# A change to a kernel

A Trainium2 kernel in raw Bass. Each change is traced through the code before it is run; then its result is given, and at the end why.

## The inputs

The reference program's inputs, by name, type and shape:

~~~text
x: float32 [1, 1024, 128]
cond_1024: float32 [1, 128]
ctx_1024: float32 [1, 6404, 128]
L0_xcond_q_mu: float32 [1, 1, 128]
L0_xcond_q_logsig: float32 [1, 1, 128]
L0_xcond_lnkv_g: float32 [128]
L0_xcond_lnkv_b: float32 [128]
L0_xcond_lnq_g: float32 [128]
L0_xcond_lnq_b: float32 [128]
L0_xcond_lnm_g: float32 [128]
L0_xcond_lnm_b: float32 [128]
L0_xcond_lnp_g: float32 [128]
L0_xcond_lnp_b: float32 [128]
L0_xcond_wk: float32 [128, 128]
L0_xcond_bk: float32 [128]
L0_xcond_wv: float32 [128, 128]
L0_xcond_bv: float32 [128]
L0_xcond_wq: float32 [128, 128]
L0_xcond_bq: float32 [128]
L0_xcond_wu: float32 [128, 128]
L0_xcond_bu: float32 [128]
L0_xcond_w1: float32 [128, 128]
L0_xcond_b1: float32 [128]
L0_xcond_w2: float32 [128, 128]
L0_xcond_b2: float32 [128]
L0_ffn_ln1_w: float32 [128]
L0_ffn_ln1_b: float32 [128]
L0_ffn_q_w: float32 [128, 128]
L0_ffn_q_b: float32 [128]
L0_ffn_k_w: float32 [128, 128]
L0_ffn_k_b: float32 [128]
L0_ffn_v_w: float32 [128, 128]
L0_ffn_v_b: float32 [128]
L0_ffn_o_w: float32 [128, 128]
L0_ffn_o_b: float32 [128]
L0_ffn_ln2_w: float32 [128]
L0_ffn_ln2_b: float32 [128]
L0_ffn_router_w: float32 [128, 16]
L0_ffn_fc1_w: float32 [16, 128, 512]
L0_ffn_fc1_b: float32 [16, 512]
L0_ffn_fc2_w: float32 [16, 512, 128]
L0_ffn_fc2_b: float32 [16, 128]
L1_xcond_ln1_w: float32 [128]
L1_xcond_ln1_b: float32 [128]
L1_xcond_ln2_w: float32 [128]
L1_xcond_ln2_b: float32 [128]
L1_xcond_Wq: float32 [1024, 128]
L1_xcond_Wkv: float32 [2048, 128]
L1_xcond_Wo: float32 [128, 1024]
L1_ffn_rW1: float32 [128, 256]
L1_ffn_rb1: float32 [256]
L1_ffn_rW2: float32 [256, 4]
L1_ffn_rb2: float32 [4]
L1_ffn_We1: float32 [4, 128, 512]
L1_ffn_be1: float32 [4, 512]
L1_ffn_We2: float32 [4, 512, 128]
L1_ffn_be2: float32 [4, 128]
~~~

## The kernel

This version passes the check below. Parts that the changes do not touch are left out, as marked.

~~~python
import concourse.bass as bass
from concourse import mybir
from contextlib import ExitStack
F32 = mybir.dt.float32
F32R = mybir.dt.float32r
BF16 = mybir.dt.bfloat16
U32 = mybir.dt.uint32
ALU = mybir.AluOpType
ACT = mybir.ActivationFunctionType
AX = mybir.AxisListType.X
ds = bass.ds
P = 128
D = 128
TOKENS = 1024
TT = TOKENS // P
# ... lines 16 to 26 left out
GROUP = 4
NG = H0 // GROUP
# ... lines 29 to 67 left out
class Core:
    def __init__(self, nc, ctx):
        self.nc, self.ctx, self.signals, self.names = nc, ctx, {}, 0
        self.ps = ctx.enter_context(nc.psum_tensor("banks", [P, 8, 512], F32))
# ... lines 72 to 87 left out
def load_constants(k, A):
    loaded, made = k.sig("constants_loaded"), k.sig("constants_made")
    with k.nc.Block() as block:
# ... lines 91 to 98 left out
        def _(pool):
            pool.memset(k.ident[:], 0.0).then_inc(made.sem, 1)
# ... lines 101 to 103 left out
            pool.affine_select(out=k.ident[:], in_=k.ident[:], compare_op=ALU.not_equal, fill=1.0, base=0,
# ... lines 105 to 108 left out
def layernorm_rows(k, src, dst, gain=None, shift=None):
    step, rooted = k.sig("norm_step"), k.sig("norm_rooted")
    over = [P, TT, D]
    with k.nc.Block() as block:
        @block.vector
        def _(v):
# ... lines 115 to 126 left out
            if gain is not None:
                step.link(v, v.tensor_tensor(dst, dst, shift.unsqueeze(1).to_broadcast(over), ALU.add))
# ... lines 129 to 135 left out
def transpose_rows(k, src, dst, gain=None, shift=None):
    turned, kept = k.sig("turned"), k.sig("turned_kept")
    with k.nc.Block() as block:
        @block.tensor
        def _(pe):
            for t in range(TT):
                pe.transpose(k.ps[:, t // 4, t % 4 * P:(t % 4 + 1) * P], src[:, t, :],
                             k.ident[:]).then_inc(turned.sem, 1)
        @block.vector
        def _(v):
            v.wait_ge(turned.sem, turned.at(4))
            if gain is None:
                v.tensor_copy(dst[:, 0:512], k.ps[:, 0, :]).then_inc(kept.sem, 1)
            else:
                v.tensor_scalar(dst[:, 0:512], k.ps[:, 0, :], gain, shift, ALU.mult, ALU.add).then_inc(kept.sem, 1)
        @block.scalar
        def _(act):
            act.wait_ge(turned.sem, turned.at(TT))
            if gain is None:
                act.activation(dst[:, 512:1024], k.ps[:, 1, :], ACT.Copy).then_inc(kept.sem, 1)
            else:
                act.activation(dst[:, 512:1024], k.ps[:, 1, :], ACT.Identity, bias=shift,
                               scale=gain).then_inc(kept.sem, 1)
    turned.total += TT
    kept.total += 2
# ... lines 161 to 193 left out
def load_context(k, A, rows, rest):
# ... lines 195 to 197 left out
    with k.nc.Block() as block:
# ... lines 199 to 205 left out
        def _(v):
            def shift(n):
                _, parts, a, tiles = pieces[n]
                v.wait_ge(rooted.sem, rooted.at(n + 1))
                v.scalar_tensor_tensor(out=k.shift[0:parts, a:a + tiles], in0=k.moments[0:parts, a:a + tiles, 0],
                                       scalar=-1.0, in1=k.stat[0:parts, 2, a:a + tiles], op0=ALU.mult,
                                       op1=ALU.mult).then_inc(shifted.sem, 1)
            for n, (piece, parts, a, tiles) in enumerate(pieces):
# ... lines 214 to 222 left out
                if n:
                    shift(n - 1)
            shift(len(pieces) - 1)
# ... lines 226 to 232 left out
        def _(act):
            for n, (piece, parts, a, tiles) in enumerate(pieces):
                act.wait_ge(shifted.sem, shifted.at(n + 1))
                for t in range(tiles):
                    last = act.activation(piece[:, t, :], piece[:, t, :], ACT.Identity,
                                          bias=k.shift[0:parts, a + t:a + t + 1],
# ... lines 239 to 243 left out
def slot_keys_values(k, rows, rest, k_high, k_low, values):
# ... lines 245 to 250 left out
    with ExitStack() as ctx:
        staged = k.sb("staged_rows", [P, 2, PREP, D], ctx=ctx)
        inputs = k.sb("slot_inputs", [P, 2, W], ctx=ctx)
        turned = k.ps[:, 0:2, :].rearrange("p b c -> p (b c)")
# ... lines 255 to 258 left out
        with nc.Block() as block:
# ... lines 260 to 263 left out
            def stage_and_keep(act, i, r, tiles, parts):
# ... lines 265 to 271 left out
                act.activation(k.zT[:, ds(at, width(tiles, parts))], turned[:, 0:width(tiles, parts)],
# ... lines 273 to 282 left out
            def turn(pe, i, r, tiles, parts):
# ... lines 284 to 287 left out
                for t in range(tiles):
                    last = pe.transpose(turned[:, t * P:t * P + parts], staged[0:parts, r, t, :],
                                        k.ident[0:parts, 0:parts])
# ... lines 291 to 305 left out
            def take_input(v, i, r, tiles, parts):
# ... lines 307 to 309 left out
                v.tensor_scalar(inputs[:, r, 0:width(tiles, parts)], turned[:, 0:width(tiles, parts)],
# ... lines 311 to 531 left out
def slot_attention(k, A, whole=True):
    with ExitStack() as ctx:
# ... lines 534 to 545 left out
        turned = k.sb("slots_turned", [P, TOKENS], ctx=ctx)
# ... lines 547 to 566 left out
        def take_queries(v, half, bank):
            cols = slice(half * 512, (half + 1) * 512)
            split_columns(k, v, bank, k.col("L0_xcond_bq"), 1.0, turned[:, cols], q_high[:, cols], q_low[:, cols])
# ... lines 570 to 581 left out
        for _ in range(ITERATIONS):
# ... lines 583 to 586 left out
            slot_normalise(k, total, vsum, turned, inverse)
            project_rows(k, turned, k.square("L0_xcond_wu"), take_update)
            layernorm_rows(k, slots[:], normed[:])
            transpose_rows(k, normed, turned, k.col("L0_xcond_lnm_g"), k.col("L0_xcond_lnm_b"))
            gelu_columns(k, k.square("L0_xcond_w1"), turned, k.col("L0_xcond_b1"), total,
                         add_to_slots("L0_xcond_b2", "cond_1024"))
            project_rows(k, total, k.square("L0_xcond_w2"), take_sum)
            layernorm_rows(k, normed[:], slots[:], gain=k.row("L0_xcond_lnp_g"), shift=k.row("L0_xcond_lnp_b"))
# ... lines 595 to 598 left out
def causal_attention(k, xaT, values, context, sent):
    nc = k.nc
    parts = nc.dram_tensor("query_key_parts", [4, P, TOKENS], F32, kind="Internal").ap()
    S = {name: k.sig("causal_" + name) for name in (
        "parted", "loaded_even", "loaded_odd", "cleared", "fill", "peak", "peaked", "negated", "turned", "shift", "score", "expd",
        "added", "kept", "back", "inverted", "context", "grouped")}
    LOADED, LOADS = ("loaded_even", "loaded_odd"), 6 * 16
    def inc(name, instruction):
        instruction.then_inc(S[name].sem, 1)
    def wait(engine, name, n):
        if n > 0:
            engine.wait_ge(S[name].sem, S[name].at(n))
    zeroed, keys_cleared = k.sig("experts_zeroed"), k.sig("causal_keys_cleared")
    with ExitStack() as ctx:
        zeros = k.sb("expert_zeros", [P, E0 * CAP * D // P], ctx=ctx)
        queries = [k.sb("queries", [P, GROUP, TOKENS], F32R, ctx=ctx) for _ in range(2)]
        keys = [k.sb("keys", [P, GROUP, TOKENS], F32R, ctx=ctx) for _ in range(2)]
        with ExitStack() as inner:
            whole = k.sb("split_whole", [P, TOKENS], ctx=inner)
            split = k.sb("split_parts", [P, 4, TOKENS], F32R, ctx=inner)
            for n, (w, b, scale) in enumerate((("L0_ffn_q_w", "L0_ffn_q_b", float(HD0) ** -0.5),
                                               ("L0_ffn_k_w", "L0_ffn_k_b", 1.0))):
                def take(v, half, bank):
                    cols = slice(half * 512, (half + 1) * 512)
                    split_columns(k, v, bank, k.col(b), scale, whole[:, cols], split[:, 2 * n, cols],
                                  split[:, 2 * n + 1, cols])
                project_columns(k, k.square(w), xaT, take)
            with nc.Block() as block:
                @block.sync
                def _(sp):
                    sp.dma_start(parts.rearrange("n p t -> p n t"), split[:].bitcast(F32)).then_inc(S["parted"].sem, 16)
                    sp.wait_ge(S["parted"].sem, 16)
                @block.gpsimd
                def _(pool):
                    for tile in keys:
                        pool.memset(tile[:].bitcast(F32), 0.0).then_inc(keys_cleared.sem, 1)
                    pool.wait_ge(keys_cleared.sem, 2)
                    for tile in keys:
                        pool.memset(tile[64:65].bitcast(F32), 1.0).then_inc(keys_cleared.sem, 1)
                    pool.wait_ge(keys_cleared.sem, 4)
                @block.vector
                def _(v):
                    inc("cleared", v.memset(zeros[:], 0.0))
                    for tile in queries:
                        inc("cleared", v.memset(tile[:].bitcast(F32), 0.0))
                    wait(v, "cleared", 3)
            S["cleared"].total += 3
        probs = k.sb("causal_probs", [P, 2, GROUP, TOKENS], ctx=ctx)
        value = k.sb("causal_value", [P, TT, 2, GROUP * 32], ctx=ctx)
        peaks = k.sb("causal_peaks", [P, GROUP, 64 + TT], ctx=ctx)
        out_sb = k.sb("causal_out", [P, TOKENS], ctx=ctx)
        inverse = k.sb("causal_inverse", [P, TT, GROUP], ctx=ctx)
        mask = k.sb("causal_mask", [P, 2, P], BF16, ctx=ctx)
        ident = k.sb("identity_short", [P, P], BF16, ctx=ctx)
        whole_mask = k.sb("whole_mask", [P, 2, P], ctx=ctx)
        piece_peaks = k.sb("causal_piece_peaks", [P, GROUP, TT, 2], ctx=ctx)
        spread = k.ps[:, 0:4, :]
        turned = k.ps[:, 4:6, :]
        out = k.ps[:, 6:8, :]
        with nc.Block() as block:
            @block.gpsimd
            def _(pool):
                pool.memset(whole_mask[:], 0.0).then_inc(S["cleared"].sem, 1)
                wait(pool, "cleared", 1)
                for n, sign in enumerate((1, -1)):
                    pool.affine_select(out=whole_mask[:, n, :], in_=whole_mask[:, n, :], compare_op=ALU.is_ge,
                                       fill=NEG, base=0, pattern=[[-sign, P]],
                                       channel_multiplier=sign).then_inc(S["cleared"].sem, 1)
                wait(pool, "cleared", 3)
                pool.tensor_copy(mask[:], whole_mask[:]).then_inc(S["cleared"].sem, 1)
                pool.tensor_copy(ident[:], k.ident[:]).then_inc(S["cleared"].sem, 1)
                pool.memset(peaks[:], 0.0).then_inc(S["cleared"].sem, 1)
                pool.memset(piece_peaks[:], NEG).then_inc(S["cleared"].sem, 1)
                wait(pool, "cleared", 7)
        S["cleared"].total += 7
        def pieces(a, b):
            return [(x, min(b, (x // 512 + 1) * 512)) for x in [a] + [c for c in (512,) if a < c < b]]
        for_peaks = [(h, t, a, b) for h in range(GROUP) for t in range(TT) for a, b in pieces(0, (t + 1) * P)]
        for_probs = [(j, h, a, b) for j in range(TT) for h in range(GROUP) for a, b in pieces(0, TOKENS - j * P)]
        NP = len(for_peaks)
# ... lines 679 to 685 stand in the diff
            for tile, order in ((queries[r], (0, 1, 0)), (keys[r], (2, 2, 3))):
                for n, part in enumerate(order):
                    sp.dma_start(tile[n * HD0:(n + 1) * HD0].bitcast(F32), parts[part, g * 32:(g + 1) * 32, :]
                                 .rearrange("(h r) t -> r h t", r=HD0)) \
                      .then_inc(S[LOADED[r]].sem, 16)
        def fill(pe, g, n):
            h, t, a, b = for_peaks[n]
            r = g % 2
            if n == 0:
                wait(pe, LOADED[r], LOADS * (g // 2 + 1))
            wait(pe, "peak", NP * g + n - 1)
            diagonal = b == (t + 1) * P
            last = pe.matmul(spread[:, n % 2, 0:b - a], queries[r][:, h, t * P:(t + 1) * P], keys[r][:, h, a:b],
                             start=True, stop=not diagonal)
            if diagonal:
                last = pe.matmul(spread[:, n % 2, b - a - P:b - a], ident[:], mask[:, 0, :], start=False, stop=True)
            inc("fill", last)
        def turn_peaks(pe, g, h):
            wait(pe, "negated", GROUP * g + h + 1)
            if h:
                wait(pe, "shift", GROUP * g + h)
            else:
                wait(pe, "context", g - 1)
            for t in range(TT):
                last = pe.transpose(turned[0:65, t // 4, t % 4 * P:(t % 4 + 1) * P], peaks[:, h, t:t + 65], k.ident[:])
            inc("turned", last)
        def score(pe, g, n):
            j, h, a, b = for_probs[n]
            r = g % 2
            if n == 0:
                wait(pe, "shift", GROUP * (g + 1))
            wait(pe, "expd", NP * g + n - 1)
            last = pe.matmul(spread[:, 2 + n % 2, 0:b - a], keys[r][:, h, j * P:(j + 1) * P],
                             queries[r][:, h, j * P + a:j * P + b], start=True, stop=a > 0)
            if a == 0:
                last = pe.matmul(spread[:, 2 + n % 2, 0:P], ident[:], mask[:, 1, :], start=False, stop=True)
            inc("score", last)
        def add(pe, g, j):
            wait(pe, "expd", NP * g + until[j + 1])
            if j == 0:
                wait(pe, "kept", g)
                wait(pe, "grouped", g + 1)
            for a, b in pieces(j * P, TOKENS):
                for h in range(GROUP):
                    last = pe.matmul(out[32 * h:32 * h + 32, a // 512, a % 512:(b - 1) % 512 + 1],
                                     value[:, j, g % 2, 32 * h:32 * h + 32], probs[:, j % 2, h, a - j * P:b - j * P],
                                     start=j == 0, stop=j == (3 if a < 512 else TT - 1))
            inc("added", last)
        def tensor_group(pe, g):
            after = None if g == NG - 1 else 0 if g is None else g + 1
            behind = 0 if g is None else BEHIND
# ... lines 737 to 744 stand in the diff
                    if m > PER_HEAD and m % PER_HEAD == 3:
                        turn_peaks(pe, after, m // PER_HEAD - 1)
            if g is not None:
# ... lines 748 to 762 stand in the diff
                                        turned[64:65], ACT.Copy))
        def scalar_group(act, g):
            after = None if g == NG - 1 else 0 if g is None else g + 1
            behind = 0 if g is None else BEHIND
            for n in range(NP + behind):
                if g is not None and n < NP:
                    j, h, a, b = for_probs[n]
                    wait(act, "score", NP * g + n + 1)
                    if h == 0 and a == 0:
                        wait(act, "added", TT * g + max(j - 1, 0))
                    inc("expd", act.activation(probs[:, j % 2, h, a:b], spread[:, 2 + n % 2, 0:b - a], ACT.Exp))
                m = n - behind - 2
                if after is not None and m > PER_HEAD and m % PER_HEAD == 3:
                    shift(act, after, m // PER_HEAD - 1)
            if after is not None:
                shift(act, after, GROUP - 1)
            if g is not None:
                wait(act, "added", TT * (g + 1))
                wait(act, "back", g)
                inc("kept", act.activation(out_sb[:].rearrange("p (b c) -> p b c", b=2), out, ACT.Copy))
        def vector_group(v, g):
            after = None if g == NG - 1 else 0 if g is None else g + 1
            if after is not None:
                for n, (h, t, a, b) in enumerate(for_peaks):
                    wait(v, "fill", NP * after + n + 1)
                    inc("peak", v.reduce_max(piece_peaks[:, h, t, a // 512:a // 512 + 1], spread[:, n % 2, 0:b - a],
                                             axis=AX))
                    if b == TOKENS:
                        wait(v, "peak", NP * after + n + 1)
                        wait(v, "turned", GROUP * after)
                        inc("peaked", v.reduce_max(peaks[:, h, 64:64 + TT], piece_peaks[:, h], axis=AX))
                        wait(v, "peaked", GROUP * after + h + 1)
                        inc("negated", v.tensor_scalar(peaks[:, h, 64:64 + TT], peaks[:, h, 64:64 + TT], -1.0, None,
                                                       ALU.mult))
            if g is not None:
                wait(v, "back", g + 1)
                rows = turned.rearrange("p b (t h c) -> p (b t) h c", t=4, h=GROUP)
                inc("inverted", v.reciprocal(inverse[:], rows[:, :, :, HD0]))
                wait(v, "inverted", g + 1)
                inc("context", v.tensor_tensor(
                    context[:, :, g * GROUP * HD0:(g + 1) * GROUP * HD0].rearrange("p t (h c) -> p t h c", h=GROUP),
                    rows[:, :, :, 0:HD0], inverse[:].unsqueeze(3).to_broadcast([P, TT, GROUP, HD0]), ALU.mult))
        def pool_group(pool, g):
            if g is not None:
                wait(pool, "added", TT * (g - 1))
                inc("grouped", pool.tensor_copy(value[:, :, g % 2, :], values[:, :, g * GROUP * 32:(g + 1) * GROUP * 32]))
        def groups(engine, part):
            for g in (None,) + tuple(range(NG)):
                part(engine, g)
        with nc.Block() as block:
            @block.sync
            def _(sp):
                load(sp, 0)
                sp.dma_start(sent[0:E0 * CAP, :].rearrange("(p r) d -> p (r d)", p=P), zeros[:]).then_inc(zeroed.sem, 16)
                for g in range(1, NG):
                    load(sp, g)
                sp.wait_ge(zeroed.sem, 16)
            @block.tensor
            def _(pe):
                groups(pe, tensor_group)
            @block.scalar
            def _(act):
                groups(act, scalar_group)
            @block.vector
            def _(v):
                groups(v, vector_group)
            @block.gpsimd
            def _(pool):
                groups(pool, pool_group)
def route(k, xt, xtT, router, weights, scatter, gather):
    nc = k.nc
    with ExitStack() as ctx:
        sb = lambda name, shape, dtype=F32: k.sb(name, shape, dtype, ctx=ctx)
        logits = sb("logits", [P, TT, E0])
        best = sb("best", [P, TT, 8])
        place = sb("best_place", [P, TT, 8], U32)
        placef = sb("best_placef", [P, TT, 2])
        probs = sb("router_probs", [P, TT, E0])
        total = sb("router_total", [P, TT, 1])
        chosen = sb("chosen", [P, TT, 2 * E0])
        before = sb("chosen_before", [P, TT + 1, 2 * E0])
        location = sb("location", [P, TT, 2 * E0])
        product = sb("route_product", [P, TT, 2 * E0])
        kept = sb("kept", [P, TT, 2])
# ... lines 847 to 901 left out
        with nc.Block() as block:
# ... lines 903 to 909 left out
            def _(v):
# ... lines 911 to 920 left out
                keep(k, v, v.reduce_sum(kept[:], both(chosen), axis=AX))
# ... lines 922 to 932 left out
                keep(k, v, v.tensor_tensor(slot[:], slot[:], kept[:], ALU.mult))
                keep(k, v, v.tensor_copy(gather[:], slot[:]))
                keep(k, v, v.tensor_scalar(kept[:], kept[:], -1.0, 1.0, ALU.mult, ALU.add))
                keep(k, v, v.tensor_tensor(spare[:], spare[:], kept[:], ALU.mult))
# ... lines 937 to 939 left out
def sixteen_experts(k, A, xt, weights, scatter, gather, sent, back):
# ... lines 941 to 943 left out
    S = {name: k.sig("expert_" + name) for name in (
        "sent", "rows", "biases", "bias_scaled", "turned", "input", "up", "gelu", "down", "scaled", "stored", "back")}
    LOADED = [k.sig(f"expert_loaded_{r}") for r in range(RING)]
    with ExitStack() as ctx:
# ... lines 948 to 988 left out
        def turn_rows(pe):
            pe.wait_ge(S["rows"].sem, 16 * E0)
            for e in range(E0):
                pe.transpose(k.ps[:, e // 4, e % 4 * P:(e % 4 + 1) * P], rows[:, e, :], k.ident[:]) \
                  .then_inc(S["turned"].sem, 1)
            pe.wait_ge(S["input"].sem, S["input"].at(4))
        def keep_turned(copy, engine, banks):
            for b in banks:
                engine.wait_ge(S["turned"].sem, S["turned"].at(4 * b + 4))
# ... lines 998 to 1033 left out
        with nc.Block() as block:
# ... lines 1035 to 1056 left out
            def _(pool):
# ... lines 1058 to 1063 left out
                for t in range(TT):
                    for n in range(2):
                        pool.indirect_dma_start(
                            out=back[:, t, n, :], out_offset=None, in_=got,
                            in_offset=bass.IndirectOffsetOnAxis(ap=gather[:, t, n:n + 1], axis=0)) \
                            .then_inc(S["back"].sem, 16)
                pool.wait_ge(S["back"].sem, 2 * TT * 16)
def causal_layer(k, A):
    with ExitStack() as outer:
# ... lines 1073 to 1075 left out
        turned = k.sb("hidden_turned", [P, TOKENS], ctx=outer)
        layernorm_rows(k, k.x[:], hidden[:])
        layernorm_rows(k, hidden[:], normed[:])
        transpose_rows(k, normed, turned, k.col("L0_ffn_ln1_w"), k.col("L0_ffn_ln1_b"))
        with ExitStack() as ctx:
            values = k.sb("values_by_head", [P, TT, H0 * 32], ctx=ctx)
            context = k.sb("attention_context", [P, TT, D], ctx=ctx)
# ... lines 1083 to 1092 left out
            project_rows(k, turned, k.square("L0_ffn_v_w"), take_values)
            causal_attention(k, turned, values, context, sent)
            transpose_rows(k, context, turned)
# ... lines 1096 to 1098 left out
        project_rows(k, turned, k.square("L0_ffn_o_w"), take_output)
        layernorm_rows(k, hidden[:], normed[:], gain=k.row("L0_ffn_ln2_w"), shift=k.row("L0_ffn_ln2_b"))
        transpose_rows(k, normed, turned)
        with ExitStack() as ctx:
# ... lines 1103 to 1106 left out
            back = k.sb("experts_back", [P, TT, 2, D], ctx=ctx)
# ... lines 1108 to 1113 left out
            route(k, normed, turned, router, weights, scatter, gather)
            sixteen_experts(k, A, normed, weights, scatter, gather, sent, back)
            with k.nc.Block() as block:
                @block.vector
                def _(v):
                    over = [P, TT, D]
                    keep(k, v, v.tensor_tensor(k.x[:], k.x[:], hidden[:], ALU.add))
                    for n in range(2):
                        keep(k, v, v.tensor_tensor(normed[:], back[:, :, n, :],
                                                   weights[:, :, n:n + 1].to_broadcast(over), ALU.mult))
                        keep(k, v, v.tensor_tensor(k.x[:], k.x[:], normed[:], ALU.add))
def dense_experts(k, A):
# ... lines 1126 to 1128 left out
    with ExitStack() as ctx:
# ... lines 1130 to 1210 left out
        with nc.Block() as block:
            @block.tensor
            def _(pe):
                for t in range(TT):
                    pe.transpose(k.ps[0:E1, t // 4, t % 4 * P:(t % 4 + 1) * P], probs[:, t, :],
                                 k.ident[:]).then_inc(S["down"].sem, 1)
# ... lines 1217 to 1288 left out
def perceiver_attention(k, A, rows):
# ... lines 1290 to 1298 left out
    with ExitStack() as ctx:
# ... lines 1300 to 1346 left out
        def inc(name, instruction, n=1):
            instruction.then_inc(S[name].sem, n)
        def wait(engine, name, value):
            if not isinstance(value, int) or value > 0:
                engine.wait_ge(S[name].sem, value)
# ... lines 1352 to 1555 left out
        def tensor_between(pe, pair, h, hp, g, gp, after, weights):
# ... lines 1557 to 1562 left out
            if g is not None:
                wait(pe, "peaked", S["peaked"].at(2) + g * 2)
                for t in range(TT):
                    last = pe.transpose(fills[0:65, t // 4, t % 4 * P:(t % 4 + 1) * P], peak[:, t:t + 65], k.ident[:])
                inc("shifted", last)
            if after:
# ... lines 1569 to 1590 left out
        def scalar_between(act, next_pair, h, hp, g, gp, after):
# ... lines 1592 to 1602 left out
            if after:
                scalar_queries(act, g + 1, hp_of(gp))
        def vector_between(v, h, hp, g, gp, after):
# ... lines 1606 to 1621 left out
            if after:
# ... lines 1623 to 1663 left out
        with nc.Block() as block:
            @block.sync
            def _(sp):
                def part(sp, pair, h, hp, g, gp, after, before):
# ... lines 1668 to 1679 left out
                    if after:
# ... lines 1681 to 1686 left out
            def _(pool):
                def part(pool, pair, h, hp, g, gp, after, before):
# ... lines 1689 to 1701 left out
            def _(pe):
                def part(pe, pair, h, hp, g, gp, after, before):
# ... lines 1704 to 1710 left out
                    tensor_between(pe, pair, h, hp, g, gp, after, weights)
# ... lines 1712 to 1716 left out
            def _(act):
                def part(act, pair, h, hp, g, gp, after, before):
# ... lines 1719 to 1721 left out
                    scalar_between(act, 0 if h is None else pair + 1, h, hp, g, gp, after)
                run(act, part)
            @block.vector
            def _(v):
                def part(v, pair, h, hp, g, gp, after, before):
# ... lines 1727 to 1729 left out
                    vector_between(v, h, hp, g, gp, after)
# ... lines 1731 to 1738 left out
def build(nc, A, out, stages=(1, 2, 3, 4)):
    with ExitStack() as ctx:
# ... lines 1741 to 1744 left out
        k.ident = k.sb("identity", [P, P])
# ... lines 1746 to 1750 left out
        k.shift = k.sb("row_shift", [P, CT + 1])
# ... lines 1752 to 1808 left out
~~~

## The check

Each version is built for the chip and then run in the instruction-level simulator with its race detector on. The run must end, and the outputs must be finite and agree with the reference within bounds. A version can fail by a data race, a semaphore race, a deadlock, NaN or inf, wrong values, a read of memory that it has not written, or a refusal by the build. The simulator fills memory that was never written with NaN and refuses most reads of bytes that still belong to an earlier tile.

## Change 1, to the kernel above

~~~diff
--- before.py
+++ after.py
@@ -679,7 +679,7 @@
         assert len(for_probs) == NP
         PER_HEAD = NP // GROUP
         until = [sum(piece[0] < j for piece in for_probs) for j in range(TT + 1)]
-        BEHIND = 8
+        BEHIND = 2
         def load(sp, g):
             r = g % 2
             wait(sp, "score", NP * (g - 1))
@@ -737,8 +737,10 @@
             for n in range(NP + behind):
                 if g is not None and n < NP:
                     score(pe, g, n)
-                if g is not None and n + 1 in [u + 4 for u in until[1:TT]]:
+                if g is not None and n + 1 - 4 in until[1:TT]:
                     add(pe, g, until.index(n + 1 - 4) - 1)
+                if g and n == BEHIND + 1:
+                    turn_back(pe, g - 1)
                 m = n - behind
                 if after is not None and m >= 0:
                     fill(pe, after, m)
@@ -748,15 +750,16 @@
                 add(pe, g, TT - 1)
             if after is not None:
                 turn_peaks(pe, after, GROUP - 1)
-            if g is not None:
-                wait(pe, "kept", g + 1)
-                if after is not None:
-                    wait(pe, "shift", GROUP * (after + 1))
-                wait(pe, "context", g)
-                for t in range(TT):
-                    last = pe.transpose(turned[:, t // 4, t % 4 * P:(t % 4 + 1) * P], out_sb[:, t * P:(t + 1) * P],
-                                        k.ident[:])
-                inc("back", last)
+            if g is not None and after is None:
+                turn_back(pe, g)
+        def turn_back(pe, g):
+            wait(pe, "kept", g + 1)
+            wait(pe, "shift", GROUP * min(g + 2, NG))
+            wait(pe, "context", g)
+            for t in range(TT):
+                last = pe.transpose(turned[:, t // 4, t % 4 * P:(t % 4 + 1) * P], out_sb[:, t * P:(t + 1) * P],
+                                    k.ident[:])
+            inc("back", last)
         def shift(act, g, h):
             wait(act, "turned", GROUP * g + h + 1)
             inc("shift", act.activation(queries[g % 2][64:65, h, :].rearrange("p (b c) -> p b c", b=2),
~~~

### Trace

Step 1. The hunks in order.
- Hunk 1: `BEHIND` goes from 8 to 2. It sets the lag of `fill` behind `score`, and appears in `tensor_group` and `scalar_group`.
- Hunk 2: the condition for `add` is rewritten. `turn_back(pe, g - 1)` is new in the loop at `n == BEHIND + 1` when `g` is 1 or more. It writes `turned` (banks 4, 5), reads `out_sb`, waits on `kept`, `shift` and `context`, and increments `back`.
- Hunk 3: the inline transposes at the end of a group go. `turn_back` is defined, and is called at the end only when `after is None`.

Step 2. Constants. `parts[part, g * 32:(g + 1) * 32]` split as `(h r)` with GROUP = 4 gives HD0 = 8. With D = 128 that makes H0 = 16 and NG = 4. `for_peaks` has per head t = 0..3 with one piece and t = 4..7 with two, so 12, and NP = 48. `for_probs` has 8 pieces for each of j = 0..3 and 4 for each of j = 4..7: also 48. `until` = 0, 8, 16, 24, 32, 36, 40, 44, 48, and PER_HEAD = 12.

Step 3. The condition for `add`. `n + 1 - 4 in until[1:TT]` holds at n = 11, 19, 27, 35, 39, 43, 47, the same set as before. The loop now runs to n = 49; n = 48 and 49 give 45 and 46, neither in the list. `add` for j = 7 follows the loop. Same calls.

Step 4. Do all `turn_peaks` and `shift` calls still occur? On the tensor engine m = n - 2 reaches 47, so m = 15, 27, 39 come at n = 17, 29, 41, and head 3 after the loop. On the scalar engine m = n - 4 reaches 45, so heads 0, 1, 2 come at n = 19, 31, 43. Each scalar `shift` follows `exp` n = 19, 31, 43, whose scores are issued after the matching `turn_peaks`. Counts are intact. For g None, behind is 0 and nothing moves.

Step 5. Could the moved `turn_back` deadlock with the vector engine? Vector after peaks of group g waits `back` for g - 1, now issued in tensor group g at n = 3. Ahead of it stand scores 0..3 and, at n = 2, `fill(g+1, 0)`. That fill waits `peak` >= 48(g+1) - 1. Vector has already made 48(g+1) increments before its wait on `back`. At n = 3 the printed order is score, `turn_back`, fill 1. Fill 2 needs 48(g+1) + 1, which vector makes after `context` of g - 1, and by then `back` is issued. With g = 1: fill 0 needs 95, vector holds 96. With g = 3 there are no fills. No cycle here.

Step 6. The waits of `turn_back(g - 1)` in group g. `kept` >= g: scalar makes it at the end of its group g - 1, after `added` >= 8g and `back` >= g - 1. `added` 8g was issued at the end of tensor group g - 1; `back` g - 1 came from `turn_back(g - 2)` at n = 3 of group g - 1. `shift` >= 4·min(g + 1, 4) is 8, 12, 16 for g = 1, 2, 3. Scalar has made 4(g + 1) by the end of its group g - 1, and `score` n = 0 already waits for that. `context` >= g - 1 comes from an earlier turn. Score 3 waits for `expd` 48g + 2, from exps that need scores 0 and 1 and `added` 8g. All reachable.

Step 7. Final call: `turn_back(pe, 3)` waits `kept` 4, `shift` 16 and `context` 3. `kept` 4 needs `added` 32 and `back` 3, the latter from `turn_back(2)` at n = 3. `context` 3 follows `back` 3. Four `back` increments in all, and vector's last wait is for 4.

Step 8. Is `turned` overwritten while someone reads it? `turn_back(g - 1)` waits until all 4(g + 1) shifts have read banks 4 and 5. The next writer is `turn_peaks(after = g + 1, h = 0)` at n = 17, which waits `context` >= g, so vector has finished reading the result of g - 1. Numbers: group 1 waits for `context` 1, group 2 for 2. In group 0 that wait is for 0 and skipped, but `score` n = 0 waited for shift 4, so the previous shifts are done. Heads 1..3 wait `shift`. After head 3, the next `turn_back` waits for all shifts again. Bank exclusivity holds too.

Step 9. `out_sb` and banks 6, 7. `kept` of g writes `out_sb` only after `back` >= g, so the transposes of g - 1 have read it. The first `add` of group g waits `kept` >= g, so `out` is not restarted under scalar's read. At n = 3 of group g no `add` of that group is issued (first at n = 11). The transposes touch banks 4 and 5, hence no bits of the accumulation in 6 and 7; the Trainium skill's page on PSUM limits their clearing to the bank written.

Step 10. `inverse`: the reciprocal of group g waits `back` g + 1, whose `turn_back(g)` waited `context` >= g, so the previous multiply has finished reading. For g = 3 that is `context` 3. Ordered without leaning on program order.

Step 11. `spread` banks. Fill n waits for peak index n - 2, score n for exp index n - 2; neither depends on `BEHIND`. Fill uses banks 0, 1 and score 2, 3. A smaller lag cannot join them.

Step 12. `queries` and `keys`. `load(sp, g)` waits for 48(g - 1) scores. Fill of group 2 now starts at n = 2 of group 1 instead of n = 8. It waits `LOADED[0]` for 192; load 2 needs 48 scores, finished with group 0, so the tensor engine only stalls. Load 3 needs 96 scores, all issued before group 2. Its wait takes the full sum of six DMAs. Row 64 of `queries` for head h is written only after fill, peak, negate and transpose of that head, a chain not tied to the lag; the scores of the older group were read by exps before it.

Step 13. `peaks`. Vector rewrites it only after `turned` >= 4·after, i.e. after all four heads of the group before are transposed. `probs` waits on `added` are unchanged: j = 0 takes 8g, and later j take j - 1 more, with `add` j - 2 issued before the first score of j + 1.

Step 14. Python names. `turn_back` is defined at the same level as `tensor_group` and is called only when the block bodies run later, so the name exists. `if g and` skips both None and 0. Each semaphore has one producing engine, and waits are monotone, so no other increments can meet them. Operands of the transposes are those of the removed lines.

Step 15. Weighing. No fault found. The riskiest new access is the late write of `turned` by `turn_back`, between the last shifts and the next `turn_peaks`; `wait(pe, "shift", GROUP * min(g + 2, NG))` and `wait(pe, "context", g - 1)` close it. The deadlock risk closes with only one or two fills issued before `back`. The parts of lines 737 to 762 outside the diff's context appear consistent. The forecast is a pass.

Verdict before the run: it passes the check (chance of passing: 94 in 100).

### Result

The version passed the check.

## Why change 1 passed

A near version deadlocked:

~~~text
DeadlockException: Deadlock detected!
simulate(): machine quiescent with 27 timeline(s) still parked — deadlock:
  core 0 I-3607: parked on SemWait { wait: SyncWait { sync_type: semaphore, id: 159, ant_name: Some("causal_score"), wait_mode: sem_ge_imm, wait_value: Some(96), wait_reg: None }, receive_overhead_ns: 0 }
  core 0 I-4156: parked on SemWait { wait: SyncWait { sync_type: semaphore, id: 154, ant_name: Some("causal_peak"), wait_mode: sem_ge_imm, wait_value: Some(97), wait_reg: None }, receive_overhead_ns: 29 }
[cut]
~~~

From that version to this one:

~~~diff
--- before.py
+++ after.py
@@ -740,5 +740,5 @@
                 if g is not None and n + 1 - 4 in until[1:TT]:
                     add(pe, g, until.index(n + 1 - 4) - 1)
-                if g and n == 5:
+                if g and n == BEHIND + 1:
                     turn_back(pe, g - 1)
                 m = n - behind
~~~

The easiest break is a deadlock over where `turn_back(pe, g - 1)` stands among the fills of the next group. In `vector_group`, the peaks of one group come first, then `wait(v, "back", g + 1)`. When the tensor engine enters group 1, vector can have made 96 `peak` increments and then needs `back` 1 before it reduces any fill of group 2.

Fill m of group 2 waits for `peak` 95 + m. Fills 0 and 1 need 95 and 96 and can go, but fill 2 needs 97. With `BEHIND = 2`, fill m is issued at n = m + 2, after the `turn_back` test of that trip. `if g and n == BEHIND + 1:` fires at n = 3, when only fill 0 has been issued, so `back` arrives in time.

The near version has `n == 5`, behind fills 0, 1 and 2. Its message shows a wait on `causal_peak` for 97, the wait of fill 2, which holds the tensor queue in front of the transposes that vector needs. The parked `causal_score` wait for 96 is likely `load(sp, 3)`, starved by the same stop. The rule comes from the code's waits and the message. The simulator pass settles nothing about the chip.

The trace in hindsight. The forecast was right. Step 5 decided it: one fill before `turn_back`, and "Fill 2 needs 48(g+1) + 1", which is 97 for g = 1, the value in the near version's message.

Step 14 is false in "Each semaphore has one producing engine": `S["cleared"]` is incremented by vector in one block and by gpsimd in a later one. This change touches neither.

Step 15 is false in "only one or two fills issued before `back`": it is exactly one in groups 1 and 2, and none in group 3, as step 5 had.

The result settles the deadlock question for the simulator.

To carry over. When a block that produces a semaphore moves into a loop on an in-order queue, count which waits are issued ahead of it, and check that none needs an increment that its consumer makes only after that block; recount when the lag constant changes.
